# A change to a kernel

A Trainium2 kernel in Tile. Each change is traced through the code before it is run; then its result is given, and at the end why.

## The reference

~~~python
import numpy as np
import jax
import jax.numpy as jnp
def _softmax(x, axis=-1):
    return jax.nn.softmax(x, axis=axis)
def _gelu(x):
    return jax.nn.gelu(x, approximate=True)
def _silu(x):
    return jax.nn.silu(x)
def _sigmoid(x):
    return jax.nn.sigmoid(x)
def _layernorm(x, axis=-1, eps=1e-5):
    m = jnp.mean(x, axis=axis, keepdims=True)
    v = jnp.var(x, axis=axis, keepdims=True)
    return (x - m) / jnp.sqrt(v + eps)
def _scatter_add(tgt, idx, src, axis=0):
    return tgt.at[idx].add(src)
def _segment_sum(src, seg, n):
    return jax.ops.segment_sum(src, seg, n)
kernel_name = 'mk_adj_resnorm_d1_adj_64_67bb22'
def setup_inputs(seed: int = 0):
    np.random.seed(seed)
    _w = jnp.asarray
    def _rec_inputs():
        import jax
        import jax.numpy as jnp
        _gk = jax.random.key(seed)
        x = -0.000929 + 1 * jax.random.normal(jax.random.fold_in(_gk, 1), (8, 2048, 64), jnp.float32)
        _w = (1.0 + jnp.arange(2048, dtype=jnp.float32)) ** -0.5
        _w = _w / _w.mean()
        _pij = jnp.clip(0.00390625 * _w[:, None] * _w[None, :], 0.0, 1.0)
        _a = jax.random.uniform(jax.random.fold_in(_gk, 2), (2048, 2048)) < _pij
        adj = _a.astype(jnp.int32)
        return x, adj
    x, adj = _rec_inputs()
    def _L0_gnn_setup():
        import jax, jax.numpy as jnp
        import numpy as np
        NEG = -1e+16
        LN_EPS = 1e-05
        def _gat_layer(h, mask, b):
            scores = jnp.einsum('...nd,...md->...nm', h, h)
            scores = jnp.where(mask, scores, NEG)
            attn = jax.nn.softmax(scores, axis=-1)
            return jnp.einsum('...nm,...md->...nd', attn, h) + b
        key = jax.random.key(seed)
        ks = jax.random.split(key, 6)
        B, N, C, H, D = (8, 2048, 64, 4, 64)
        x = jax.random.normal(ks[0], (B, N, C), dtype=jnp.float32)
        graph = jax.random.randint(ks[1], (N, N), 0, 2, dtype=jnp.int32)
        bnd_h = float(np.sqrt(6.0 / (C + D)))
        Wh = jax.random.uniform(ks[2], (H, D, C), jnp.float32, -bnd_h, bnd_h)
        bh = jnp.zeros((H, D), jnp.float32)
        bnd_o = float(np.sqrt(6.0 / (H * D + D)))
        Wo = jax.random.uniform(ks[3], (D, H * D), jnp.float32, -bnd_o, bnd_o)
        bo = jnp.zeros((D,), jnp.float32)
        gamma = jnp.ones((D,), jnp.float32)
        beta = jnp.zeros((D,), jnp.float32)
        return {'x': x, 'graph': graph, 'Wh': Wh, 'bh': bh, 'Wo': Wo, 'bo': bo, 'gamma': gamma, 'beta': beta}
    _L0_gnn_all = _L0_gnn_setup()
    _L0_gnn_in = {k: v for k, v in _L0_gnn_all.items() if k in ('Wh', 'bh', 'Wo', 'bo', 'gamma', 'beta', )}
    del _L0_gnn_all
    return {
        "x": x,
        "adj": adj,
        "L0_gnn_Wh": _L0_gnn_in["Wh"],
        "L0_gnn_bh": _L0_gnn_in["bh"],
        "L0_gnn_Wo": _L0_gnn_in["Wo"],
        "L0_gnn_bo": _L0_gnn_in["bo"],
        "L0_gnn_gamma": _L0_gnn_in["gamma"],
        "L0_gnn_beta": _L0_gnn_in["beta"],
    }
def reference(x, adj, L0_gnn_Wh, L0_gnn_bh, L0_gnn_Wo, L0_gnn_bo, L0_gnn_gamma, L0_gnn_beta):
    import jax
    import jax.numpy as jnp
    def _L0_gnn_ref(x, graph, Wh, bh, Wo, bo, gamma, beta):
        import jax, jax.numpy as jnp
        import numpy as np
        NEG = -1e+16
        LN_EPS = 1e-05
        def _gat_layer(h, mask, b):
            scores = jnp.einsum('...nd,...md->...nm', h, h)
            scores = jnp.where(mask, scores, NEG)
            attn = jax.nn.softmax(scores, axis=-1)
            return jnp.einsum('...nm,...md->...nd', attn, h) + b
        B, N, C = x.shape
        H, D, _ = Wh.shape
        mask = graph + jnp.eye(N, dtype=graph.dtype) > 0
        h = jnp.einsum('bnc,hdc->bhnd', x, Wh)
        out_h = _gat_layer(h, mask[None, None], bh[None, :, None, :])
        cat = jnp.transpose(out_h, (0, 2, 1, 3)).reshape(B, N, H * D)
        z = jax.nn.leaky_relu(cat, negative_slope=0.2)
        h2 = jnp.einsum('bnk,dk->bnd', z, Wo)
        out2 = _gat_layer(h2, mask[None], bo)
        z2 = jax.nn.leaky_relu(out2, negative_slope=0.2)
        mu = jnp.mean(z2, axis=-1, keepdims=True)
        var = jnp.mean(jnp.square(z2 - mu), axis=-1, keepdims=True)
        out = (z2 - mu) * jax.lax.rsqrt(var + LN_EPS) * gamma + beta
        return out
    x = _layernorm(x + _L0_gnn_ref(x, adj, L0_gnn_Wh, L0_gnn_bh, L0_gnn_Wo, L0_gnn_bo, L0_gnn_gamma, L0_gnn_beta), axis=-1)
    return x
~~~

## The kernel

This version passes the check below. Parts that the changes do not touch are left out, as marked.

~~~python
from contextlib import ExitStack
import math
import concourse.bass as bass
import concourse.tile as tile
from concourse import mybir
from concourse.masks import make_identity
from concourse._compat import with_exitstack
F32 = mybir.dt.float32
I32 = mybir.dt.int32
BF16 = mybir.dt.bfloat16
U8 = mybir.dt.uint8
U16 = mybir.dt.uint16
# ... lines 13 to 28 left out
def general_kernel(ctx: ExitStack, tc: tile.TileContext, x, adj, Wh, bh, Wo, bo, gamma, beta, out):
    nc = tc.nc
    B, N, C = x.shape
    H, D, _ = Wh.shape
    P = 128
    NB = N // P
    GI = 2
    GR = GI * P
    NG = NB // GI
# ... lines 38 to 72 left out
    def transpose_x(bp, st):
        xT[bp] = big.tile([P, N], F32, tag="xT", name=f"xT{bp}", bufs=2)
        for c in range(N // 512):
            p = bank(f"px{bp}_{c}")
# ... lines 77 to 99 left out
    hNs = [big.tile([P, NB, 3, D], F32, name=f"hN{k}") for k in range(2)]
    h2N = big.tile([P, NB, 3, D], F32, name="h2N")
# ... lines 102 to 112 left out
    class Unit:
# ... lines 114 to 117 left out
        def prepare(self):
# ... lines 119 to 127 left out
            for c in range(N // 512):
                p = bank(f"ph{n}_{c}")
# ... lines 130 to 132 left out
            for c in range(NB // 4):
                p = bank(f"pn{n}_{c}")
# ... lines 135 to 141 left out
        def scores(self, g, step):
# ... lines 143 to 145 left out
            if half == 0:
                if r not in bias:
                    load_mask(r)
                for j in range(2):
                    self.E[g, i, j] = (slot(F32, f"e{n}_{g}_{i}_{j}"),
                                       small.tile([P, 2], F32, tag="mx", name=f"mx{n}_{g}_{i}_{j}"))
            ps = [psum.tile([P, HALF], F32, tag="s", name=f"s{n}_{g}_{step}_{j}") for j in range(2)]
# ... lines 153 to 167 left out
        def values(self, g, between):
            n = self.n
            O = [psum.tile([P, GR], F32, tag=f"o{j}", name=f"o{n}_{g}_{j}", bufs=1) for j in range(2)]
            def turned(m):
                p = bank(f"pt{n}_{g}_{m}")
# ... lines 173 to 176 left out
                t = work.tile([P, 512], F32, tag="et", name=f"et{n}_{g}_{m}", bufs=2)
# ... lines 178 to 183 left out
            for m in range(NB):
# ... lines 185 to 188 left out
                ahead = turned(m + 1) if m + 1 < NB else None
                for j in range(2):
                    nc.tensor.matmul(O[j], self.hN[:, m, j:j + 2, :].rearrange("p a d -> p (a d)"),
                                     t[:, j * GR:(j + 1) * GR], start=(m == 0), stop=(m == NB - 1))
# ... lines 193 to 197 left out
            rz = work.tile([P, GR], F32, tag="rz", name=f"rz{n}_{g}")
            z = work.tile([P, GR], F32, tag="z", name=f"z{n}_{g}")
# ... lines 200 to 207 left out
        def project(self, g, z):
            p = bank(f"pp{self.n}_{g}")
# ... lines 210 to 224 left out
        def finish(self, g, z):
            n, K = self.n, 2 * GI
            p = bank(f"pf{n}_{g}")
# ... lines 228 to 232 left out
            y = work.tile([P, K, D], F32, tag="y", name=f"y{n}_{g}", bufs=2)
            def norm(src, tag):
                st = small.tile([P, 4, K], F32, tag="st", name=f"st{n}_{g}_{tag}", bufs=2)
                sq = work.tile([P, K, D], F32, tag="rz", name=f"sq{n}_{g}_{tag}")
# ... lines 237 to 292 left out
def fast_kernel(ctx: ExitStack, tc: tile.TileContext, x, adj, Wh, bh, Wo, bo, gamma, beta, out, flag):
    nc = tc.nc
    B, N, C = x.shape
    H, D, _ = Wh.shape
    P = 128
    NB = N // P
# ... lines 299 to 302 left out
    ROW = Q * PW
# ... lines 304 to 314 left out
    assert NS * SET == N - BASE and HUB % 4 == 0 and BASE <= HUB <= 64 and NS % S10 == 0 and (NS - ROT) % S10 == 0
# ... lines 316 to 332 left out
    dram = ctx.enter_context(tc.tile_pool(name="scratch", bufs=1, space=bass.MemoryType.DRAM))
# ... lines 334 to 340 left out
    def two(name, tag="s", **kw):
# ... lines 342 to 344 left out
    def rows_tile(name):
# ... lines 346 to 363 left out
    table1 = dram.tile([N, ROW], F32, name="table1")
# ... lines 365 to 374 left out
    maskh = const.tile([P, NB, HUB * H], U8, name="maskh")
# ... lines 376 to 383 left out
    def start_x(i):
        t = xrow[i] = rows_tile(f"x{i}")
# ... lines 386 to 388 left out
        runs = list(spans(i * P, P))
# ... lines 390 to 395 left out
    def save_x(i):
        nc.sync.dma_start(out=table1[i * P:(i + 1) * P, :], in_=xrow[i].rearrange("n q c -> n (q c)"))
# ... lines 398 to 448 left out
    def weights():
        pw = two("pw")
# ... lines 451 to 460 left out
    def more_weights():
        po = two("po")
# ... lines 463 to 497 left out
    def hub_mask(k):
        pm = two(f"pm{k}")[:, 0, :8 * HUB]
# ... lines 500 to 510 left out
    def hub_mask_sets(b0):
        pm = two(f"pms{b0}")[:, 0, :]
# ... lines 513 to 520 left out
    def hub_columns():
        py = two("pyh")
# ... lines 523 to 528 left out
    def turn_x(i):
        tp = two(f"px{i}")
        turn(tp[:, 0, :], xrow[i])
        nc.scalar.copy(xT[:, :, i * P:(i + 1) * P], tp[:, 0, :].rearrange("c (q n) -> c q n", q=Q))
    def hub_scores(i, lower):
        sps = [two(f"sh{i}_{t}") for t in range(2)]
# ... lines 535 to 556 left out
    def hub_values(i, t):
        for v in range(2):
            for k in range(2):
                for p in range(2):
                    for u in range(2):
                        c0 = (2 * p + k) * HW + (2 * v + u) * HV
                        nc.tensor.matmul(hubo[t][half(u), v, k * PO + p * K1:k * PO + (p + 1) * K1], hub_es[i % 2][t][:, c0:c0 + 64],
                                         xrow[i][:, 2 * t + k, sums(p)], start=(i == 0 and k == 0 and p == 0),
                                         stop=(i == NB - 1), skip_group_check=True)
# ... lines 566 to 620 left out
    def load_adj(r, t, m):
# ... lines 622 to 624 left out
        raw = early.tile([120, NCH], I32, tag="raw", name=f"raw{r}_{t}_{m}", bufs=3)
        nc.sync.dma_start(out=raw[ns:np_], in_=byset[1:, s0:s0 + ns, m * NCH:(m + 1) * NCH])
        (_, node, n), = firsts(s0, ns)
        nc.sync.dma_start(out=raw[:ns], in_=adj[node:node + n, m * NCH:(m + 1) * NCH])
        if m == 0:
            ahead[r, t] = early.tile([120, 2, HALFN + 80], BF16, tag="a", name=f"a{r}_{t}", bufs=5)
# ... lines 631 to 634 left out
        if m == 1:
# ... lines 636 to 638 left out
            for h in range(2):
# ... lines 640 to 647 left out
                assert c + w <= NS
# ... lines 649 to 659 left out
    def make_keys(r, t3, new):
        n = in_round[r]
        groups = [(t, min(S10, n - S10 * t)) for t in range(3 * t3, min(3 * t3 + 3, (n + S10 - 1) // S10))]
        pk = new(f"pk{r}_{t3}")
        for b in range(2):
            for i, (t, ns) in enumerate(groups):
                for h in range(2):
                    c = (2 * t3 + h) * 32
                    nc.tensor.matmul(pk[c:c + 32, b, :], powers_of(ns, t % 3), ahead[r, t][:ns * SET, h, b * 512:(b + 1) * 512],
                                     start=(i == 0), stop=False, tile_position=(0, c))
            for h in range(2):
                c = (2 * t3 + h) * 32
                nc.tensor.matmul(pk[c:c + 32, b, :], adds, number[:, h, b * 512:(b + 1) * 512],
                                 start=False, stop=True, tile_position=(0, c))
        part = slice(2 * t3 * 32, (2 * t3 + 2) * 32)
        keep_keys(keys[r % 2][part, :], pk[part], nc.vector.tensor_copy if r == 0 else nc.scalar.copy)
    def pick(r):
# ... lines 677 to 679 left out
        def top(src, dst, last):
            def job():
# ... lines 682 to 684 left out
            return job
# ... lines 686 to 699 left out
        runs = [(64 * k, s0 + w_r * k, min(w_r, n_r - w_r * k)) for k in range((n_r + w_r - 1) // w_r)]
        def slots():
            nc.vector.tensor_copy(over[:, 2 * r + 1:2 * r + 2], best[:, P - 1:P])
            pb = two(f"pb{r}")[:, 0, :] if r == 0 else bank[0]
# ... lines 704 to 710 left out
        slots.turns = True
        todo.append(slots)
        def members(a, b):
            def job():
# ... lines 715 to 721 left out
            return job
# ... lines 723 to 733 left out
    def gather(table, s, layer, new):
        t = rows[layer, s] = new(f"g{layer}_{s}")
        if layer == 1:
            s = set0(s // 2) + s % 2
        bound = {} if layer == 2 and place(s) < RING else dict(bounds_check=N - 1, oob_is_err=False)
        nc.gpsimd.indirect_dma_start(out=t.rearrange("n q c -> n (q c)"), out_offset=None, in_=table,
                                     in_offset=bass.IndirectOffsetOnAxis(ap=index[:, s:s + 1], axis=0), **bound)
    def own_rows(m):
        s0, w = quad(m)
        t = held["x", m] = work.tile([P, 2 * GM], F32, tag="xo", name=f"xo{m}", bufs=2)
        src = xT[:, :, BASE:].rearrange("c q (k s) -> c s q k", s=NS)[:, s0:s0 + w]
        nc.gpsimd.tensor_copy(t[:, :w * Q * SET].rearrange("c (s q k) -> c s q k", s=w, q=Q), src)
# ... lines 746 to 804 left out
        for hp in range(HP):
            for p in range(2):
                src = z[:, hp, :, p * 4 * SET:(p + 1) * 4 * SET].rearrange("k s (w n) -> k s w n", w=4)
                dst = ph[half(p), :].rearrange("k (w s n) -> k s w n", w=4, s=2)
                nc.tensor.matmul(dst, woT[:, hp, :], src, start=(hp == 0), stop=(hp == HP - 1))
    def keep_own(g, ph):
        t = held["own", g] = work.tile([P, GM], F32, tag="own", name=f"own{g}")
        nc.vector.tensor_copy(t, ph)
        nc.gpsimd.tensor_copy(own[:, :, set0(g) * SET:(set0(g) + 2) * SET].rearrange("c q (j n) -> c j q n", j=2),
                              t.rearrange("c (j q n) -> c j q n", j=2, q=Q))
    def second_rows(g, pr):
        nc.tensor.transpose(pr, held.pop(("own", g)), ident)
    def keep_rows(g, pr):
        r = rowts[g % 4]
        nc.vector.tensor_tensor(r[:GM, 1:1 + P], pr, bob[:GM].rearrange("n p d -> n (p d)"), OP.add)
        dst = table2[BASE:, :].rearrange("(n s) (q c) -> s q n c", s=NS, q=Q)
        for j in range(2):
            (nc.scalar if j and g >= NG - 2 else nc.sync).dma_start(out=dst[set0(g) + j], in_=r[j * Q * SET:(j + 1) * Q * SET])
    xbs = [early.tile([P, 8, D], F32, name="xb"), share[5][:, :8 * D].rearrange("p (b d) -> p b d", b=8)]
    table3 = dram.tile([NV + 1, P, 8 * D], F32, name="table3")
    def nodes(v, ap, tile):
        four = tile.rearrange("(t n) b d -> n t b d", n=32)
        for a in range(2):
            s = 8 * v + 4 * a
            w = min(4, NS - s)
            if w <= 0:
                continue
            for t in range(4):
                p0 = t * 32 + a * SET
                rest = ap[2 * (t % 2) + t // 2::4, BASE:, :].rearrange("f (k s) c -> k f s c", s=NS)[1:, :, s:s + w, :]
                yield (tile[p0 + 1:p0 + SET].rearrange("p (f w) c -> p f (w c)", f=2)[:, :, :w * D],
                       rest.rearrange("k f s c -> k f (s c)"))
            for s1, node, n in firsts(s, w):
                for t in range(2):
                    k0 = s1 - s
                    yield (four[a * SET][2 * t:2 * t + 2].rearrange("u (f w) c -> u f (w c)", f=2)[:, :, k0 * D:(k0 + n) * D],
                           ap.rearrange("(f u v) n c -> v u f (n c)", f=2, u=2)[t, :, :, node * D:(node + n) * D])
    def load_own(v):
        t = xbs[v % len(xbs)]
        if v == NV:
            for p in range(2):
                nc.sync.dma_start(out=t[p * 64:p * 64 + HUB, :Q], in_=x[p::2, :HUB, :].rearrange("q n c -> n q c"))
            return
        for dst, src in nodes(v, x, t):
            nc.sync.dma_start(out=dst, in_=src)
    def add_beta(v):
        t = xbs[v % len(xbs)]
        nc.vector.tensor_tensor(t, t, bet.unsqueeze(1).to_broadcast([P, 8, D]), OP.add)
        nc.sync.dma_start(out=table3[v], in_=t.rearrange("p b d -> p (b d)"))
    todo = {}
    def more(n):
        for _ in range(n):
            if pieces:
                load_adj(*pieces.pop(0))
    make_powers()
    nc.gpsimd.memset(over, 0.0)
    nc.gpsimd.memset(cand, 0.0)
    make_lows()
    more(2)
    turn_x(0)
    weights()
    hub_links()
    hub_columns()
    load_x(2)
    load_x(3)
    picks = []
    def some(n):
        for _ in range(n):
            if picks:
                picks.pop(0)()
    def turns():
        return bool(picks) and getattr(picks[0], "turns", False)
    hub_es = [es, [work.tile([P, 2, 512], F32, tag="xTg", name=f"eh{k}", bufs=3).rearrange("p a b -> p (a b)") for k in range(2)]]
    for e in es + hub_es[1]:
        nc.vector.memset(e[:, 4 * HW:964], 1.0)
    saved = 0
    LOOK = 5
    hubo += [two(f"oh{t}", "o") for t in range(2)]
    for i in range(NB):
        if ROWS <= i + 4 < NB:
# ... lines 885 to 901 stand in the diff
            load_parameters()
            nc.gpsimd.memset(rall[:, NG:, :], 1.0)
            nc.gpsimd.memset(rall2, 1.0)
            for k in range(SET):
                nc.gpsimd.memset(bits[:, k:k + 1], N << k)
            nc.gpsimd.memset(shifts[:, 2:3], EPS)
            nc.gpsimd.memset(ones, 1.0)
            for t in rowts + xbs[:1]:
                nc.gpsimd.memset(t, 1.0)
        lower = [i < 2 or i > 13 or i > 4 and t == 0 for t in range(2)]
        sp = hub_scores(i, lower)
        for t in range(2):
# ... lines 914 to 920 stand in the diff
            make_numbers()
        else:
            for t in range(2):
                hub_values(i - 1, t)
        if i == 1:
            hub_mask(1)
        if i + 2 < NB:
# ... lines 928 to 936 stand in the diff
        if i in (12, 13, 14):
            hub_mask_sets((i - 12) * 8)
    tp = two("t_0")
    for j in range(2):
        turn(tp[:, j, :], rows[1, j])
    held["T", 1, 0] = work.tile([P, 2, 512], F32, tag="xTg", name="xTg0", bufs=3)
    nc.scalar.copy(held["T", 1, 0], tp)
    for g in range(2):
        cat = two(f"cat_{g}")
        columns(g, cat)
        keep_columns(g, cat)
    for t in range(2):
        hub_values(NB - 1, t)
    assert saved == NB
    rest = [job for job in picks if getattr(job, "later", False)]
    for job in picks:
        if job not in rest:
            job()
    for t in range(2):
        hub_end(t)
    for e in es:
        nc.vector.memset(e[:, 16 * M:16 * M + 64 - M], 1.0)
    begin.close()
    psumk = ctx.enter_context(tc.tile_pool(name="psumk", reuse_waits="tile", bufs=1, space=bass.MemoryType.PSUM))
    bank = [psumk.tile([P, 512], F32, name=f"bank{k}") for k in range(2)]
    begin = ExitStack()
    psum1 = begin.enter_context(tc.tile_pool(name="psum1", reuse_waits="tile", bufs=1, space=bass.MemoryType.PSUM))
    def one(name, tag):
        return psum1.tile([P, 2, 512], F32, tag=tag, name=name)
    def late_two(name):
        return one(name, "S")
    NU = (NS + 3) // 4
    sets = [[NS - 1]] + [list(range(4 * u, 4 * u + 4)) for u in range(NU - 1)]
    assert NS % 8 == 1
    def side(u):
        return (u - 1) % 2 if u else 0
    bd = [t.rearrange("p (k q n) -> p k q n", k=4, q=Q) for t in (share[2][:, :512], share[2][:, 512:], share[4])]
    es2 = [t.rearrange("p (b k n) -> p b k n", b=2 * Q, k=4) for t in share[:2]]
    esh = [share[5][:, k * 488:(k + 1) * 488] for k in range(2)]
    ownb = share[3][:, :Q * 2 * HUB].rearrange("c (q p n) -> c q p n", q=Q, p=2)
    linked = maskh[:, 1:10, :].rearrange("p m n -> p (m n)")[:, :NS * SET].rearrange("p (s k) -> p s k", k=SET)
    def spread_own(u):
        w = len(sets[u])
        for p in range(2):
            src = own[half(p), :, sets[u][0] * SET:(sets[u][0] + w) * SET]
            nc.scalar.copy(bd[u % 3][half(p), :w, :, 16 * p:16 * p + SET], src.rearrange("c q (k n) -> c k q n", k=w))
    def clear_own():
        nc.vector.memset(ownb, 0.0)
        for p in range(2):
            nc.vector.tensor_copy(ownb[half(p), :, p, :], ownh[half(p)].rearrange("c t (k n) -> c (t k) n", k=2))
    def clear_ends():
        nc.vector.memset(es2[0][:, :, :, 2 * SET:], 1.0)
        nc.vector.memset(es2[0][:, :, :1, SET:2 * SET], 1.0)
    def link():
        for k in (slice(0, RING - 1), slice(NS - 1, NS)):
            nc.vector.tensor_scalar(index[:, k], index[:, k], N - 1, None, OP.bitwise_and)
        nc.vector.tensor_scalar(linked, mask.rearrange("p s (k h) -> p s k h", h=H)[:, :, :, 0], 0.0, None, OP.is_equal)
    W2 = D + 2
    hub_order = [NHB] + list(range(NHB))
    oh2 = bank[1]
    def hub_block(k, t):
        b = hub_order[k]
        rows["h", k] = t
        n = BASE if b == NHB else hub_sets(b)[1] * SET
        s0 = b * S10
        src = table2[:BASE, :] if b == NHB else table2[BASE:, :].rearrange("(k s) c -> s k c", s=NS)[s0:s0 + n // SET]
        nc.sync.dma_start(out=t.rearrange("n q c -> n (q c)")[:n], in_=src)
    def hub_scores2(k, sp):
        b = hub_order[k]
        n = BASE if b == NHB else hub_sets(b)[1] * SET
        held["sh", k] = sp
        for q in range(Q):
            if b == NHB:
                keys = ownh[:, q // 2, q % 2 * HUB:q % 2 * HUB + n]
            else:
                keys = own[:, q, b * S10 * SET:b * S10 * SET + n]
            nc.tensor.matmul(sp[:n, q * 2 * HUB:(q + 1) * 2 * HUB], keys, ownb[:, q, :, :].rearrange("c p n -> c (p n)"),
                             start=True, stop=True)
    def hub_lift2(k):
        b = hub_order[k]
# ... lines 1017 to 1046 left out
    picks = rest
# ... lines 1048 to 1050 left out
    for i in range(-3, NG + 3):
# ... lines 1052 to 1076 left out
        if 0 <= i + LOOK < NG and i > -3:
            for j in range(2):
                gather(table1, 2 * (i + LOOK) + j, 1, rows_tile)
        if NG - LOOK <= i < NG - 1:
            for j in range(2):
                k = 2 * (i - NG + LOOK) + j
                hub_block(k, rows_tile(f"gh{k}"))
        if i + 6 < NG and i % 2 == 0 and i >= -2:
            own_rows((i + 6) // 2)
# ... lines 1086 to 1093 left out
        if i >= 0:
            if turns():
                some(1)
            more(1)
            if todo3 and i == todo3[0][0]:
                r = todo3.pop(0)[1:]
                make_keys(*r, late_two)
                if r == (1, 1):
                    picks += pick(1)
                    done = 2 * FIRST
            if not picks:
                ready = done
            if not picks and not todo3 and done < NS:
                picks = pick(2)
                done = NS
            assert i + 1 + LOOK >= NG or set0(i + 1 + LOOK) + 1 < ready
# ... lines 1110 to 1136 left out
        for _ in range((2 if i < 22 or i % 2 else 1) if i >= 0 else 0):
            if not turns():
                some(1)
# ... lines 1140 to 1150 left out
    assert not picks and not pieces and not todo3 and done == NS and not ahead_of_second
# ... lines 1152 to 1165 left out
    def gathers(u):
        for s in sets[u]:
            gather(table2, s, 2, rows2)
# ... lines 1169 to 1208 left out
    def norm(name, i, vals, dens, nb, store, beside=False):
# ... lines 1210 to 1230 left out
        def mean(k):
            def job():
                nc.vector.tensor_reduce(st[:, k, :], y, AX.X, OP.add)
            return job
        def centre(k):
            def square():
                sqs[k] = late.tile([P, 8, D], F32, tag="sq", name=f"sq{k}_{name}", bufs=4)[:, :nb]
                nc.scalar.square(flat(sqs[k]), flat(y))
            def job():
                nc.vector.scalar_tensor_tensor(y, col(st[:, k, :]), -1.0 / D, y, OP.mult, OP.add)
                acts.append(square)
            return job
        def var(k):
# ... lines 1244 to 1250 left out
            def job():
                roots[k] = late.tile([P, 8], F32, tag="var", name=f"var{k}_{name}", bufs=6)[:, :nb]
                nc.vector.tensor_reduce(roots[k], sqs.pop(k), AX.X, OP.add)
                acts.append(root)
            return job
# ... lines 1256 to 1289 left out
    def work_on(u, t):
        for job in jobs.pop((u, t), ()):
            job()
# ... lines 1293 to 1318 left out
    for u in range(-3, NU + 6):
        if 0 <= u < NU:
# ... lines 1321 to 1328 left out
            if a == 1 or u == 0:
                parts = norm_sets((u - 1) // 2 if u else NV - 1, op)
                for job in parts[0][0]:
                    job()
# ... lines 1333 to 1347 left out
        for _ in range(2 if u == -3 else 1):
# ... lines 1349 to 1368 left out
    assert not jobs and not acts
# ... lines 1370 to 1400 left out
~~~

## The check

Each version is built for the chip and then run in the instruction-level simulator with its race detector on. The run must end, and the outputs must be finite and agree with the reference within bounds. A version can fail by a data race, a semaphore race, a deadlock, NaN or inf, wrong values, a read of memory that it has not written, or a refusal by the build. The simulator fills memory that was never written with NaN and refuses most reads of bytes that still belong to an earlier tile. Tile gives a tile its slot at its first write; tiles of one tag take their slots in the order in which the code first writes them, while other ready work may be reordered; a deadlock over slots is found when the kernel is built. The race detector takes semaphore waits and drains, with what follows from them, as order. Queue order serves between TensorE's matmuls and transposes, except in the row-tile case below; on another engine it does not order a compute instruction's write after an earlier compute instruction's read, whatever the distance. It also counts as data races, when nothing orders them, two engines on one PSUM bank and 32-partition quadrant, reads included; two matmuls from different row tiles of one tiling mode into one bank and quadrant; and two Pool instructions in which different Q7 cores both read or both write the same 16 partitions, the cores being counted from each operand's start partition. A wait on an engine's compute instruction covers its earlier compute instructions. Most reads of SBUF or PSUM bytes last written under another tensor's name are refused, padding included.

## Change 1, to the kernel above

~~~diff
--- before.py
+++ after.py
@@ -885,17 +885,18 @@
             start_x(i + 4)
         if i + 4 < NB:
             load_x(i + 4)
+        if i == NB - 2:
+            assert not any(getattr(job, "turns", False) for job in picks)
+            for j in range(2):
+                gather(table1, j, 1, rows_tile)
+            own_rows(0)
+            own_rows(1)
         if i == NB - 1:
-            assert not any(getattr(job, "turns", False) for job in picks)
-            for g in range(LOOK - 2):
-                for j in range(2):
-                    gather(table1, 2 * g + j, 1, rows_tile)
-                if g == 0:
-                    own_rows(0)
-                    own_rows(1)
+            for s in range(2, 2 * (LOOK - 2)):
+                gather(table1, s, 1, rows_tile)
         more(2 if i < 5 or i == NB - 1 else 1)
         for _ in range(0 if i < 4 else 1 if i < 9 else 2):
-            if saved < min(i + 2, NB):
+            if saved < min(i + (2 if i < 12 else 3), NB):
                 save_x(saved)
                 saved += 1
         if i == 9:
@@ -914,7 +915,7 @@
             hub_lift(i, t, sp[t], lower[t])
             if t == 0 and 9 <= i < 13:
                 hub_by_sets(i - 9)
-            some(2)
+            some(2 + t)
         if i == 0:
             turn_x(1)
             hub_mask(0)
@@ -928,9 +929,9 @@
             turn_x(i + 2)
         if i == 1:
             more_weights()
-        if i in (2, 4):
-            make_keys(0, (i - 2) // 2, two)
-            if i == 4:
+        if i in (2, 5):
+            make_keys(0, (i - 2) // 3, two)
+            if i == 5:
                 picks = pick(0)
         if i == 13:
             make_keys(1, 0, two)
~~~

### Trace

**Step 1. The diff, hunk by hunk.**
- Hunk 1a: the assert on `turns` jobs, `gather(table1, 0/1, 1, rows_tile)` and `own_rows(0)`, `own_rows(1)` move from i = NB-1 to i = NB-2. The gathers for s = 2..5 stay at NB-1. Touched: DRAM tile `table1`, `index`, the slots of `rows_tile`, tag `xo`, `xT`.
- Hunk 1b: the bound on `save_x` becomes `i + 3` from i = 12 on. Touched: `saved`, `table1`.
- Hunk 2: `some(2)` becomes `some(2 + t)`, so five jobs per trip instead of four.
- Hunk 3: `make_keys(0, 1, two)` and `pick(0)` move from i = 4 to i = 5. Touched: `ahead` tiles (tag `a`, 5 slots), `keys`, `picks`.

**Step 2. Constants.** `NB = N // P` = 2048 / 128 = 16, so the early gathers stand at i = 14 and the later ones at i = 15. `LOOK = 5`, so the old code issued s = 0..5 at i = 15. The new code issues 0, 1 at 14 and `range(2, 6)` at 15. The set of gathers and their order are the same. No gather is lost or doubled.

**Step 3. Hunk 3: does `make_keys(0, 1)` at i = 5 overrun the five `a` slots?** `more(2)` runs before the loop, then `more(2)` for i < 5 and `more(1)` after, up to i = NB-2. The m values 0 and 1 are visible, and if they are the only two, each tile takes two pieces. Pieces issued up to i = 2 are 8, which is tiles 0..3. `make_keys(0, 0)` then reads tiles 0..2. Up to i = 5 the pieces are 2 + 10 + 1 = 13, so tile 6 has its first write, and tiles 3..6 are live. That is four of five slots. The readers of 3..5 come at the end of that same trip. By i = 13 there are 21 pieces, so tiles 6..10 are live, five slots, and that count does not depend on the moved call. The piece list itself is left out, so this rests on two pieces per tile. Nothing printed shows an overrun.

**Step 4. Is `index[:, 0:2]` ready at i = 14?** Old: `pick(0)` at the end of i = 4, up to four jobs per trip for i = 5..14, so up to 40 jobs before the gather at i = 15. New: `pick(0)` at the end of i = 5, up to five jobs per trip for i = 6..13, which is up to 8 × 5 = 40 jobs before i = 14. The counts are equal, and the same `picks` list is used. The assert on `turns` therefore sees the same remaining list, provided nothing else adds to it. The old i = 13 and i = 14 trips consumed from this same list as well. This suspicion closes by the arithmetic.

**Step 5. Slots of `rows_tile`.** The gathered tiles share the helper with `xrow` tiles. `start_x` last creates x15 at i + 4 = 15, so i = 11. The tiles written at i = 14 are the next two in order. They take the slots of the two oldest x tiles. The old code at i = 15 had to find six such slots, the youngest of them five x tiles further on, whose readers `hub_values` end at trip i for block i - 1. The two oldest are at least as free, provided they are saved already; `save_x` has issued blocks 0..14 by then, if step 6 agrees. The helper's slot count is left out. No fault appears here.

**Step 6. Is `table1` complete when s = 0 and 1 are gathered?** The only printed writer is `nc.sync.dma_start(out=table1[i * P:(i + 1) * P, :], ...)` in `save_x`. The loop is `for _ in range(0 if i < 4 else 1 if i < 9 else 2)`, with the guard `saved < min(i + (2 if i < 12 else 3), NB)`.
- i = 0..3: no save, `saved` = 0.
- i = 4, 5, 6, 7, 8: one each, bounds 6..10 not binding, `saved` = 5.
- i = 9: 7 (bound 11). i = 10: 9 (bound 12). i = 11: 11 (bound 13).
- i = 12: 13 (bound 15). i = 13: 15 (bound 16).
- i = 14: the first turn makes 16, the second is stopped by NB.

Under the old bound `i + 2`, i = 12 gave 13 against 14 and i = 13 gave 15 against 15. The relaxed bound therefore admits no extra save. The limit at i = 13 is the two-turn range, not the guard.

**Step 7. Position inside trip 14.** The block `if i == NB - 2:` with the gathers stands above `more(...)` and above the save loop. So when `gather(table1, 0, 1, rows_tile)` is traced, `saved` is 15. Rows 1920..2047 of `table1` have no earlier writer in the code. The save of block 15 is traced a few lines later. Tile takes dependencies from code order, so that save becomes a write after read against the gather and is kept behind it. No semaphore makes the gather wait for it. In the old code the gather stood at i = 15, after `saved` had reached 16.

**Step 8. Are those rows really addressed?** `in_offset=IndirectOffsetOnAxis(ap=index[:, s:s + 1], axis=0)` reads up to 128 rows named by the picked neighbours, with `bounds_check=N - 1`. Rows 1920..2047 are in bounds and are not skipped. The weight of a late node is about 0.5 of the mean, so a node of mean weight links to about 128 × 0.0039 × 0.5 = 0.25 of them. A set holds SET nodes, all but the first spaced NS apart; `raw` has 120 rows for S10 sets, and `BASE <= 64` with `NS % 8 == 1` and `NS % S10 == 0` fits SET = 13, NS = 153. Two sets then expect around six such links. Their absence from both sets is very improbable.

**Step 9. Remaining place: `own_rows(0)` and `own_rows(1)` at i = 14.** They read `xT[:, :, BASE:]` strided by NS, up to node 1902 for late k. `turn_x(i + 2)` writes block 15 at i = 13, since `i + 2 < NB` admits 13. The columns up to 2047 are therefore written before trip 14. Two tiles of tag `xo` with `bufs=2` fit. This closes, in contrast to `table1`.

**Step 10. Weighing.** The job counts, `a` slots and `xT` agree. The DRAM table is one block short at the first gather, on every schedule. The gather fetches scratch rows not yet written, NaN in the simulator, which would also spread into the scores if the read itself were let through. The read comes first, so the forecast is a read of unwritten memory, with NaN as the second possibility.

Verdict before the run: it reads memory that it has not written, or goes out of bounds (chance of passing: 4 in 100).

### Result

The version produced NaN or inf.

~~~text
NonfiniteError: table1_98 has 1560 nan elements, 2.7777777777777777% of the runs that the gather moves
~~~

## Trying a fix

Step 7 found it: `table1_98` is `table1`, and the 1560 NaN elements, 2.7777777777777777% of the runs, are likely rows of unsaved block 15. All sixteen saves must precede trip 14; starting double saves at i = 8 supplies that and keeps the early gathers.

~~~diff
--- before.py
+++ after.py
@@ -896,5 +896,5 @@
                 gather(table1, s, 1, rows_tile)
         more(2 if i < 5 or i == NB - 1 else 1)
-        for _ in range(0 if i < 4 else 1 if i < 9 else 2):
+        for _ in range(0 if i < 4 else 1 if i < 8 else 2):
             if saved < min(i + (2 if i < 12 else 3), NB):
                 save_x(saved)
~~~

The saves now total 4 after i = 7, then 6, 8, 10, 12, 14 and 16 after i = 13; the bounds 10 to 16 admit each. Block 15 is loaded at i = 11, so its save is legal, and the gather at i = 14 waits for it. No tile or job is added. A later fault over left-out slots or `index` may still be hidden, but the job count is unchanged. Chance of passing: 88 in 100.

The patched version passed the check.

The run confirms that tracing the last save before the gathers cures the fault, though the patched version was not run on a chip. It keeps the early gathers and gives up no part of the change; double saves merely start one trip earlier. "All sixteen saves must precede trip 14" is too strict: saves inside that trip but above the gather would also do. The other hunks were not tested alone.

## Why change 1 failed

The deciding rule comes from how Tile works: it takes dependencies from code order, so a gather waits only for the writes to `table1` that are traced before it. In the kernel before the change the gathers stood at i = NB-1, after trip 14 had brought `saved` to 16.

A chip would be harmed too: no semaphore orders the save of block 15 before the gathers at i = 14, so neighbour rows from that block would be whatever HBM held (not run).

The trace in hindsight. The cause forecast was right, and steps 6 and 7 decided it. Step 10 is false in its ranking, "The read comes first, so the forecast is a read of unwritten memory": the check reported NaN elements, the outcome placed second. Step 8's conclusion that late rows are really addressed is borne out in kind, but its SET = 13 and NS = 153 were inferred, and no run shows them. Step 3 rests on two pieces per tile and step 5 on the left-out slot count. The patched version keeps the moved gathers, `some(2 + t)` and the later `make_keys`, and passes, so neither doubt became a fault in the simulator. Step 6 is right that the relaxed bound admits no extra save in the failing version; with double saves from i = 8 it does, since `i + 2` would stop trip 13 at 15.

To carry over. When a gather from a DRAM scratch table moves to an earlier trip, count the saves traced before its new place, inside that trip too; relaxing a guard adds no save while the per-trip count is the binding limit.
